# A change to a kernel

A Trainium2 kernel in raw Bass. Each change is traced through the code before it is run; then its result is given, and at the end why.

## The inputs

The reference program's inputs, by name, type and shape:

~~~text
x: float32 [16, 112, 256]
ctx_1024: float32 [16, 375, 256]
L0_attn_wq: float32 [256, 64]
L0_attn_bq: float32 [64]
L0_attn_wk: float32 [256, 64]
L0_attn_bk: float32 [64]
L0_attn_wv: float32 [256, 64]
L0_attn_bv: float32 [64]
L0_attn_wo: float32 [64, 256]
L0_attn_bo: float32 [256]
L0_xattn_Wqkv: float32 [256, 768]
L0_xattn_bqkv: float32 [768]
L0_xattn_Wqkv_aux: float32 [256, 768]
L0_xattn_bqkv_aux: float32 [768]
L0_xattn_Wo: float32 [256, 256]
L0_xattn_bo: float32 [256]
L0_xattn_g: float32 [16]
L0_ffn_W_exp: float32 [256, 1024]
L0_ffn_b_exp: float32 [1024]
L0_ffn_up_weights: float32 [10, 512, 2, 2]
L0_ffn_up_bias: float32 [1024]
L0_ffn_down_weights: float32 [10, 512, 2, 2]
L0_ffn_W_con: float32 [1024, 256]
L0_ffn_b_con: float32 [256]
L0_ffn_down_bias: float32 [256]
L1_attn_qkv_w: float32 [768, 256]
L1_attn_out_w: float32 [256, 256]
L1_xattn_W_q: float32 [256, 256]
L1_xattn_W_kv: float32 [256, 512]
L1_ffn_w_gate: float32 [704, 256]
L1_ffn_w_up: float32 [704, 256]
L1_ffn_w_down: float32 [256, 704]
~~~

## The kernel

This version passes the check below. Parts that the changes do not touch are left out, as marked.

~~~python
from contextlib import ExitStack
import concourse.bass as bass
from concourse import mybir
F32 = mybir.dt.float32
BF16 = mybir.dt.bfloat16
I32 = mybir.dt.int32
ACT = mybir.ActivationFunctionType
ALU = mybir.AluOpType
AX = mybir.AxisListType
B, T, D = 16, 112, 256
TC, KT = 375, 125
NK = TC // KT
KD = D // 128
G = 4
NG = B // G
H, HD = 16, 16
HS = 64
HID = 1024
NHT = HID // 128
FF = 704
BLK = 16
# ... lines 22 to 25 left out
CHB = -(-3 * FF * D // 128 // BLK // NCH)
EXPONENT = 0x7F800000
# ... lines 28 to 34 stand in the diff
    def __call__(self, name):
# ... lines 36 to 38 left out
def bcast(ap, dim, n):
    shape = list(ap.shape)
    shape.insert(dim, n)
    return ap.unsqueeze(dim).broadcast_to(shape)
def build(nc, a, c, out):
    with ExitStack() as ctx:
        def sb(name, shape, dt=F32):
            return ctx.enter_context(nc.sbuf_tensor(name, shape, dt))
# ... lines 47 to 49 left out
        PS = ps("PS", [128, 4, 512])
        PT = ps("PT", [128, 2, 512])
        PO = ps("PO", [128, 2, 512])
        X = sb("X", [T, B, D])
        ident = sb("ident", [128, 128])
        identb = sb("identb", [T, T], BF16)
        causal = sb("causal", [T, T])
        causalb = sb("causalb", [T, T], BF16)
        headsum = sb("headsum", [128, 128])
        rope = sb("rope", [T, 2, HD])
        a_wqk = sb("a_wqk", [128, KD, 2, HS])
# ... lines 61 to 66 stand in the diff
        x_wa = sb("x_wa", [128, KD, 2 * D])
        x_wo = sb("x_wo", [128, KD, D])
        x_bqk = sb("x_bqk", [128, 2, KD])
# ... lines 70 to 73 left out
        x_g = sb("x_g", [KT, H])
        x_gate = sb("x_gate", [KT, 2, H])
        pmask = sb("pmask", [128, 8])
        x_kb = sb("x_kb", [128, 2, KD, 2])
        x_qb = sb("x_qb", [128, KD, 2])
        f_up = sb("f_up", [128, KD, HID])
        f_turned = sb("f_turned", [128, KD, HID])
# ... lines 81 to 87 left out
        ln_less = sb("ln_less", [T, 2])
        f_down = sb("f_down", [128, NHT, D])
# ... lines 90 to 98 left out
        m_wgu = (f_up[:, :, 0:FF], f_down[:].rearrange("p t d -> p (t d)")[:, 0:KD * FF].rearrange("p (k n) -> p k n", k=KD))
# ... lines 100 to 102 left out
        stats = sb("stats", [T, G, 6])
# ... lines 104 to 109 stand in the diff
        tick_g = sb("tick_g", [1, 5])
        eps_ln = sb("eps_ln", [128, 1])
        eps_rms = sb("eps_rms", [128, 1])
        qT = sb("qT", [128, KD, 4 * T])
        kT = sb("kT", [128, KD, T + TC])
# ... lines 115 to 119 left out
        negmax = sb("negmax", [T, H, 2])
        sums = sb("sums", [T, 2, 2, H])
        rden = sb("rden", [T, 2, H])
# ... lines 123 to 126 left out
        big = sb("big", [128, 9232])
# ... lines 128 to 134 left out
        def ln_vector(v, n, src, w, nb, dst=None):
            ln_measure(v, n, src, w, nb)
            ln_apply(v, n, src, w, nb, dst)
        def ln_measure(v, n, src, w, nb=1):
# ... lines 139 to 146 left out
        def ln_apply(v, n, src, w, nb=1, dst=None):
# ... lines 148 to 151 left out
            last.then_inc(s("ln_xn"), 1)
        def ln_scalar(act, n, w, nb):
            act.wait_ge(s("ln_meanvar"), w + NORMS[n])
            act.activation(logvar[:, 0:nb], meanvar[:, 0:nb, 1], ACT.Ln,
                           bias=eps_ln[0:T, :]).then_inc(s("ln_logvar"), 1)
            act.wait_ge(s("ln_logvar"), w + NORMS[n])
            act.activation(rstd[:, 0:nb], logvar[:, 0:nb], ACT.Exp,
                           scale=-0.5).then_inc(s("ln_rstd"), 1)
# ... lines 160 to 299 stand in the diff
                sp.wait_ge(s(read), b * each + at)
                sp.dma_start(ctxn[:], ctx_tiles[b + 1]).then_inc(s("ctx"), 16)
        def rounds(engine, body):
# ... lines 303 to 310 left out
        NB2 = NK + 1
# ... lines 312 to 320 left out
        rd2 = sums[:].rearrange("p a b h -> p (a b h)")[:, 0:16].rearrange("p (e w r) -> p e w r", e=2, w=2)
        F0, F1 = PT[:, 0, :], PT[:, 1, :]
        def has(b):
            return not isinstance(b, int) or 0 <= b < B
# ... lines 325 to 333 stand in the diff
            for r in range(B - 1, B + 2):
                body(r, r % 2)
        def halves(i):
            return ((0, 1), (2, 3)) if i % 2 == 0 else ((2, 3), (0, 1))
        def p2_tensor(pe):
# ... lines 339 to 393 left out
            def maxima(b, m):
                for e in range(2):
                    last = pe.transpose(F1[:, e * T:(e + 1) * T], nm2[:, m, e, :, :].rearrange("p r x -> p (r x)"), ident[0:T, 0:T])
                last.then_inc(s("x_nt"), 1)
            def turned(b, m):
                at_least(pe, "x_oev", b * 2 + (m + 1))
                for j in range(4):
                    last = pe.transpose((F0, F1)[m][0:T, j * 128:(j + 1) * 128], oT2[:, m, j, :], ident[:])
                last.then_inc(s("x_tr"), 1)
# ... lines 403 to 409 left out
            def body(r, par):
# ... lines 411 to 490 left out
                if has(r - 2):
# ... lines 492 to 495 left out
                    for k in range(KD):
# ... lines 497 to 503 stand in the diff
                if not has(r - 1):
# ... lines 505 to 507 left out
                act.activation(prob2[:, e, g:g + 2, :, :].rearrange("p r c q -> p r (c q)"), PS[0:KT, g:g + 2, 0:NB2 * T],
                               ACT.Exp).then_inc(s("x_probs"), 1)
            def sums_out(b, m):
                act.wait_ge(s("x_pv"), b * 4 + (2 * m + 2))
                act.activation(oT2[:, m, :, :].rearrange("p j t -> p (j t)"), PO[:, 0, 0:4 * T], ACT.Copy).then_inc(s("x_oev"), 1)
            def queries_keys(b, par, m):
                act.wait_ge(s("x_qk"), b * 2 + (m + 1))
                for e in range(2):
                    last = act.activation(qe[par][:, m, e, :], PH[:, 0:T], ACT.Identity,
                                          scale=pmask[:, 2 + e:3 + e], bias=x_qb[:, m, e:e + 1])
# ... lines 518 to 527 left out
            def body(r, par):
# ... lines 529 to 541 left out
                if has(r - 3):
                    act.activation(xnall[0:T, r - 3, :], X[:, r - 3, :], ACT.Identity, scale=rstd[:, 0:1],
                                   bias=ln_less[:, 1:2]).then_inc(s("ln_xn"), 1)
# ... lines 545 to 548 left out
                if has(r + 1):
                    for f in range(2):
                        act.wait_ge(s("x_ctr"), r * 2 + (f + 3))
                        act.activation(ctxT[:, f, :], (F0, F1)[f][:, 0:TC], ACT.Copy).then_inc(s("x_ctxT"), 1)
                exponentials(r, 6)
                if has(r + 1):
                    queries_keys(r + 1, 1 - par, 0)
# ... lines 556 to 567 stand in the diff
                if not has(r):
                    return
                v.wait_ge(s("x_unit"), r * NU + (i + 1))
                for part, (lo, hi) in enumerate(((0, T), (T, T + TC))):
                    last = v.tensor_reduce(nm2[:, m, e, g:g + 2, 16 * (1 - e) + part], PS[0:T, g:g + 2, lo:hi], AX.X,
                                           ALU.max, negate=True)
                last.then_inc(s("x_max"), 1)
            def shifted(b, par, m):
                v.wait_ge(s("x_nt"), b * 2 + (m + 1))
                q = qe[par][:, m, :, :].rearrange("p e t -> p (e t)")
                v.tensor_tensor(q, F1[:, 0:2 * T], q, ALU.add).then_inc(s("x_qm"), 1)
# ... lines 579 to 589 left out
            def body(r, par):
# ... lines 591 to 626 left out
                if has(r - 2):
                    v.wait_ge(s("x_op"), r - 1)
                    v.wait_ge(s("x_xb"), r - 1)
                    v.tensor_tensor(X[:, r - 2, :], PH[0:T, 0:D], X[:, r - 2, :], ALU.add).then_inc(s("x_x"), 1)
                    v.wait_ge(s("x_x"), r - 1)
                    v.memset(tick_v[:, 1:2], 0.0)
                    if has(r - 3):
# ... lines 634 to 642 stand in the diff
            for w in range(2):
                for m in range(KD):
# ... lines 645 to 657 stand in the diff
            fold.load(0)
# ... lines 659 to 669 stand in the diff
            for i in range(B, NF):
                fold.stage(i)
        def p3_tensor(pe):
            pe.wait_ge(s("f_ready"), 1)
            def inputs(g):
                pe.wait_ge(s("f_xs"), g + 1)
                for k in range(KD):
                    for j in range(G):
                        last = pe.transpose(PT[:, k, j * T:(j + 1) * T], xn[:, j, k * 128:(k + 1) * 128],
                                            ident[0:T, 0:T])
                last.then_inc(s("f_tr"), 1)
# ... lines 681 to 734 left out
            def turned(g):
                v.wait_ge(s("f_tr"), g + 2)
                v.tensor_copy(xnT[:], PT[:, :, 0:G * T]).then_inc(s("f_xnT"), 1)
# ... lines 738 to 796 left out
            def weighted(vals):
                for m in range(KD):
                    for e in range(2):
                        j = 2 * m + e
                        for g in range(4):
                            last = pe.matmul(SUM4[32 * g:32 * g + HD + 1, j * T:(j + 1) * T], vals[0:T, NK, 8 * m + 2 * g + e, :],
                                             prob4[:, g, j, :], start=True, stop=True)
                last.then_inc(s("r_pv"), 1)
            def turned():
                for j in range(4):
                    last = pe.transpose(TURN4[0:T, j * 128:(j + 1) * 128], oT4[:, j * T:(j + 1) * T], ident[:])
                last.then_inc(s("r_tr"), 1)
# ... lines 809 to 964 left out
        BANK_A, BANK_B = PT[:, 0, :], PT[:, 1, :]
        STEPS5 = ((0, 1), (2, 3), (4, 5))
        def p5_tensor(pe):
            def scores(q, k, j):
                for at, n in enumerate(STEPS5[j]):
                    m, t = n // NK, n % NK
                    for r in range(4):
                        rows = slice(32 * r, 32 * r + 32)
                        last = pe.matmul(PS[0:KT, r, at * 2 * T:(at + 1) * 2 * T], k[rows, m, T + t * KT:T + (t + 1) * KT],
                                         q[rows, m, :, :].rearrange("p e t -> p (e t)"), start=True, stop=True)
                last.then_inc(s("c_scores"), 1)
            def weighted(v, j):
                for n in STEPS5[j]:
                    m, t = n // NK, n % NK
                    for g in range(2):
                        for c in range(4):
                            at = (2 * m + g) * T
                            h = 4 * g + c
                            last = pe.matmul(PO[32 * c:32 * c + HD + 1, 0, at:at + T], v[:, t, 8 * m + h, :],
                                             prob5[:, n, h // 2, h % 2 * T:(h % 2 + 1) * T],
                                             start=n == 0 and g == 0, stop=t == NK - 1, skip_group_check=True)
                last.then_inc(s("c_pv"), 1)
# ... lines 987 to 1000 left out
            def turned(r):
                pe.wait_ge(s("c_oT"), r - 1)
                for g in range(4):
                    last = pe.transpose(PO[0:T, 0, g * 128:(g + 1) * 128], oT5[:, g * T:(g + 1) * T], ident[:])
                last.then_inc(s("c_back"), 1)
# ... lines 1006 to 1155 left out
            def body(b, q, first=False):
                if not first:
                    gp.wait_ge(s("c_xtr"), b)
                    take_wait(gp)
                gp.tensor_copy(xn[:, 0, :], xnall[0:T, b, :]).then_inc(s("c_xs"), 1)
                for m in range(KD):
                    gp.wait_ge(s("c_q"), b * 2 + (m + 1))
                    gp.tensor_tensor(q[:, m, :, :], bcast(qT[:, m, 0:T], 1, 2), bcast(pmask[:, 2:4], 2, T),
                                     ALU.mult).then_inc(s("c_qm"), 1)
# ... lines 1165 to 1235 left out
            def body(b, ahead=True):
                gate(b + 1)
                up(b + 1, 0)
                turn(b)
                up(b + 1, 1)
                if ahead:
                    tokens(b + 2)
                down(b)
# ... lines 1244 to 1267 left out
            def body(b, ahead=True):
                gate(b + 1)
                turn(b)
                if ahead:
                    act.wait_ge(s("m_u"), b * 2 + 4)
                    tokens(b + 2)
# ... lines 1274 to 1324 left out
        raw_r = big[:, 0:8 * D].rearrange("p (m d) -> p m d", m=8)
# ... lines 1326 to 1329 left out
        swork = [big[:, 4096 + i * CHB * BLK:4096 + (i + 1) * CHB * BLK] for i in range(2)]
        class Fold:
            def __init__(self, gp):
                self.gp, self.done = gp, 0
# ... lines 1334 to 1340 stand in the diff
                self.done += 1
# ... lines 1342 to 1379 left out
            def column(self):
                gp = self.gp
                gp.wait_ge(s("ld_col"), 16 * (NHT + 4))
                for k in range(3):
                    old, new = (f_col, f_hb) if k % 2 == 0 else (f_hb, f_col)
                    pairs = [(lo, lo | 1 << k) for lo in range(NHT) if not lo >> k & 1]
                    for q, ab in enumerate(pairs):
                        for r in range(2):
                            for col in range(2):
                                co = f_high[:, k, q, 2 * r + col:2 * r + col + 1]
                                self.step((new, f_colp)[col][:, ab[r]:ab[r] + 1], old[:, ab[col]:ab[col] + 1], co, ALU.mult)
                    self.settle()
                    self.step(new[:], new[:], f_colp[:], ALU.add)
                    self.settle()
# ... lines 1394 to 1411 stand in the diff
            for t in range(NHT):
                for k in range(KD):
                    last = pe.transpose(PS[:, t // 2, (t % 2) * D + k * 128:(t % 2) * D + (k + 1) * 128],
                                        f_turned[:, k, t * 128:(t + 1) * 128], ident[:])
            last.then_inc(s("f_back"), 1)
        def back_scalar(act):
            act.wait_ge(s("f_back"), 1)
            act.activation(f_down[:].rearrange("p t d -> p (t d)"), PS[:].rearrange("p b n -> p (b n)"),
                           ACT.Copy).then_inc(s("f_ready"), 1)
        def setup_loads_1(sp):
            sp.dma_start(f_down[:], a["L0_ffn_W_con"].rearrange("(t p) n -> p t n", p=128)).then_inc(s("ld_con"), 16)
# ... lines 1423 to 1439 left out
        def loads_3(sp):
# ... lines 1441 to 1443 left out
            gate, up = a["L1_ffn_w_gate"], a["L1_ffn_w_up"]
            for dst, src in ((gu[:, 0:n // 128, :], gate[0:n].rearrange("(t p) d -> p t d", p=128)),
                             (gu[0:FF - n, n // 128, :], gate[n:FF]),
                             (gu[FF - n:128, n // 128, :], up[0:n + 128 - FF]),
# ... lines 1448 to 1460 stand in the diff
            pe.wait_ge(s("c_x"), B)
            for k in range(KD):
# ... lines 1463 to 1468 left out
                if k == 0:
                    for t in range(NTD):
                        n = min(128, FF - t * 128)
                        for m in range(2):
                            dst = (PT[0:n, t // 2, :] if t < 4 else PO[0:n, 0, :])[:, (t % 2) * D + m * 128:(t % 2) * D + (m + 1) * 128]
# ... lines 1474 to 1483 left out
        def p6_weights_vector(v):
            v.wait_ge(s("m_wtr"), 2)
            v.tensor_copy(m_wd[:, 0:4, :], PT[:].rearrange("p b (t n) -> p (b t) n", n=D))
# ... lines 1487 to 1494 stand in the diff
            last.then_inc(s("r_wcopy"), 1)
            v.wait_ge(s("r_wcopy"), 1)
            v.wait_ge(s("ld_r"), 64)
            v.tensor_copy(c_wk[:], raw_kv[:].rearrange("p k (n e) -> p k n e", e=2)[:, :, :, 0])
            v.tensor_copy(c_wv[:], raw_kv[:].rearrange("p k (n e) -> p k n e", e=2)[:, :, :, 1]).then_inc(s("w_done"), 1)
            v.memset(m_flat[:, 3 * FF * D // 128:], 0.0).then_inc(s("w_done"), 1)
        PH = PO[:, 1, :]
        Xg = X[:].rearrange("p (g j) d -> p g j d", j=G)
# ... lines 1503 to 1510 stand in the diff
        NCONST, NW = 5, 10
        block = ctx.enter_context(nc.Block())
        @block.sync
        def _(sp):
# ... lines 1515 to 1528 stand in the diff
                for i in range(2):
                    sp.dma_start(x_bqk[:, i, :], a["L0_xattn_bqkv"][i * D:(i + 1) * D].rearrange("(m p) -> p m", p=128)).then_inc(s("ld_w"), 16)
                sp.dma_start(x_bka[:], a["L0_xattn_bqkv_aux"][D:2 * D].rearrange("(m p) -> p m", p=128)).then_inc(s("ld_w"), 16)
                sp.dma_start(x_bv[:], a["L0_xattn_bqkv"][2 * D:3 * D].partition_broadcast(T)).then_inc(s("ld_w"), 16)
                sp.dma_start(x_bva[:], a["L0_xattn_bqkv_aux"][2 * D:3 * D].partition_broadcast(KT)).then_inc(s("ld_w"), 16)
                sp.dma_start(x_bo[:], a["L0_xattn_bo"].partition_broadcast(T)).then_inc(s("ld_w"), 16)
                sp.dma_start(x_g[:], a["L0_xattn_g"].partition_broadcast(KT)).then_inc(s("ld_w"), 16)
# ... lines 1536 to 1542 left out
            for lo, hi in OUT:
                sp.wait_ge(s("m_x"), hi + 1)
                sp.dma_start(out[lo:hi].rearrange("b t d -> t b d"), X[:, lo:hi, :]).then_inc(s("stored"), 16)
            sp.wait_ge(s("stored"), 16 * len(OUT))
        @block.gpsimd
        def _(gp):
            gp.memset(tick_g[:], 0.0).then_inc(s("tick"), 1)
            gp.wait_ge(s("tick"), 1)
# ... lines 1551 to 1557 stand in the diff
            gp.wait_ge(s("ld_f"), 16 * 2)
            gp.tensor_tensor(f_bo[:], f_bo[:], f_bd[:], ALU.add).then_inc(s("f_bias"), 1)
# ... lines 1560 to 1563 left out
            p5_gpsimd(gp)
# ... lines 1565 to 1578 stand in the diff
            p5_scalar(act)
# ... lines 1580 to 1583 left out
        def _(v):
            v.memset(eps_ln[:], LN_EPS).then_inc(s("consts"), 1)
            v.memset(tick_a[:], 0.0)
# ... lines 1587 to 1604 stand in the diff
            p4_vector(v)
# ... lines 1606 to 1608 left out
            p6_weights_vector(v)
# ... lines 1610 to 1621 stand in the diff
            p4_tensor(pe)
# ... lines 1623 to 1639 left out
    sign = np.where(np.arange(HD) % 2 == 0, -1, 1).astype(np.float32)
    c["rope"] = np.stack([np.cos(wide), np.sin(wide) * sign], 1).astype(np.float32)
    return c
def kernel(**inputs):
# ... lines 1644 to 1648 left out
    arrays, args, consts = {}, {}, {}
    for name, value in inputs.items():
        v = _np.ascontiguousarray(value)
        arrays[f"in_{name}"] = v
        args[name] = nc.dram_tensor(f"in_{name}", v.shape, _mybir.dt.from_np(v.dtype), kind="ExternalInput").ap()
    for name, v in constants().items():
        arrays[f"const_{name}"] = v
        consts[name] = nc.dram_tensor(f"const_{name}", v.shape, _mybir.dt.from_np(v.dtype), kind="ExternalInput").ap()
# ... lines 1657 to 1660 left out
~~~

## The check

Each version is built for the chip and then run in the instruction-level simulator with its race detector on. The run must end, and the outputs must be finite and agree with the reference within bounds. A version can fail by a data race, a semaphore race, a deadlock, NaN or inf, wrong values, a read of memory that it has not written, or a refusal by the build. The simulator fills memory that was never written with NaN and refuses most reads of bytes that still belong to an earlier tile.

## Change 1, to the kernel above

~~~diff
--- before.py
+++ after.py
@@ -28,7 +28,7 @@
 ROUND = 0.75 * 2.0 ** 23
 BELOW = 1.0 - 2.0 ** -22
 OUT = ((0, 6), (6, 11), (11, 14), (14, 16))
-NORMS = {"a": 0, "x": NG, "f": 2 * NG, "r": 2 * NG + B, "c": 3 * NG + B, "m": 3 * NG + 2 * B}
+NORMS = {"f": NG, "r": NG + B, "c": 2 * NG + B, "m": 2 * NG + 2 * B}
 class Sems:
     def __init__(self, nc, ctx):
         self.nc, self.ctx, self.made = nc, ctx, {}
@@ -61,6 +61,7 @@
         a_wv = sb("a_wv", [128, KD, HS])
         a_wo = sb("a_wo", [HS, D])
         a_bqk = sb("a_bqk", [HS, 2])
+        a_bqs = sb("a_bqs", [HS, 1])
         a_bv = sb("a_bv", [T, HS])
         a_bo = sb("a_bo", [T, D])
         x_w = sb("x_w", [128, KD, 3 * D])
@@ -104,6 +105,11 @@
         meanvar = sb("meanvar", [T, G, 2])
         logvar = sb("logvar", [T, G])
         rstd = sb("rstd", [T, G])
+        n_stats = sb("n_stats", [T, G, 6])
+        n_meanvar = sb("n_meanvar", [T, G, 2])
+        n_logvar = sb("n_logvar", [T, G])
+        n_rstd = sb("n_rstd", [T, G])
+        y_less = sb("y_less", [T, G])
         xn = sb("xn", [T, G, D])
         xnT = sb("xnT", [128, KD, G * T])
         tick_v = sb("tick_v", [1, 3])
@@ -160,140 +166,236 @@
         def ln_shift(act, n, w):
             act.wait_ge(s("ln_rstd"), w + NORMS[n])
             act.activation(ln_less[:, 0:1], rstd[:, 0:1], ACT.Copy, scale=-1.0).then_inc(s("ln_less"), 1)
-            act.wait_ge(s("ln_less"), w * 2 - 1)
+            act.wait_ge(s("ln_less"), w * 2 + (NG - 1))
             act.activation(ln_less[:, 1:2], meanvar[:, 0, 0:1], ACT.Copy, scale=ln_less[:, 0:1]).then_inc(s("ln_less"), 1)
-            act.wait_ge(s("ln_less"), w * 2)
+            act.wait_ge(s("ln_less"), w * 2 + NG)
             act.activation(tick_a[:, 0:1], tick_a[:, 1:2], ACT.Copy)
-        def ln_tensor(pe, count, nb, src=xn):
-            pe.wait_ge(s("ln_xn"), count)
-            for k in range(KD):
-                for j in range(nb):
-                    last = pe.transpose(PS[:, k, j * T:(j + 1) * T], src[:, j, k * 128:(k + 1) * 128],
-                                        ident[0:T, 0:T])
-            last.then_inc(s("ln_tr"), 1)
-        def ln_copy(act, n, w, nb):
-            act.wait_ge(s("ln_tr"), w)
-            act.activation(xnT[:, :, 0:nb * T], PS[:, 0:KD, 0:nb * T], ACT.Copy).then_inc(s("ln_xnT"), 1)
         def take_wait(gp, at=0):
             gp.tensor_tensor(tick_g[:, at:at + 1], tick_g[:, 3:4], tick_g[:, 4:5], ALU.add)
-        def norm_a(g):
-            return g + 1 if isinstance(g, int) and g < 2 else g * 2 - 1
-        def groups(engine, body, between=None):
-            for g in range(NG):
-                body(g, norm_a(g + 1) if g + 1 < NG else None, norm_a(g + 1) + 1 if 0 < g < NG - 1 else 2 * NG - 1 if g else None)
-                if between and g == NG - 2:
-                    between(engine)
+        def ours(g):
+            return 0 <= g < NG
         def p1_vector(v):
-            def norm_next(g, w):
-                ln_vector(v, "a", lambda j: Xg[:, g, j, :], w, G)
-            def norm_last(g, w):
-                v.wait_ge(s("a_x"), g + 1)
-                v.memset(tick_v[:, 1:2], 0.0)
-                ln_vector(v, "a", lambda j: Xg[:, g, j, :], w, G, dst=lambda j: xnallg[:, g, j, :])
-            def body(g, w_next, w_last):
-                w = g + 1
-                v.wait_ge(s("a_qkv"), w)
-                v.tensor_scalar(kT[0:HS, 0, 0:G * T], PS[0:HS, 3, 0:G * T], a_bqk[:, 1:2], None,
-                                ALU.add).then_inc(s("a_k"), 1)
-                v.tensor_tensor(p1v, PO[0:T, 0, 0:G * HS].rearrange("p (j h) -> p j h", j=G),
-                                bcast(a_bv[:], 1, G), ALU.add).then_inc(s("a_v"), 1)
-                v.wait_ge(s("a_scores"), w)
-                v.scalar_tensor_tensor(out=p1s, in0=PT[0:T, 0, 0:G * T].rearrange("p (j k) -> p j k", j=G),
-                                       scalar=HS ** -0.5, in1=bcast(causal[:], 1, G),
-                                       op0=ALU.mult, op1=ALU.add).then_inc(s("a_masked"), 1)
-                v.wait_ge(s("a_masked"), w)
-                v.tensor_reduce(negmax[:, 0:G, 0], p1s, AX.X, ALU.max, negate=True).then_inc(s("a_max"), 1)
-                v.wait_ge(s("a_probs"), w)
-                v.reciprocal(rden[:, 0, 0:G], sums[:, 0, 0, 0:G]).then_inc(s("a_rden"), 1)
-                if w_next is not None:
-                    if isinstance(g, int):
-                        v.wait_ge(s("ld_x"), 16)
-                    norm_next(g + 1, w_next)
-                if w_last is not None:
-                    norm_last(g - 1, w_last)
-                v.wait_ge(s("a_rden"), w)
-                v.wait_ge(s("a_out"), w)
-                v.wait_ge(s("a_xb"), w)
+            def norm_in(g):
                 for j in range(G):
-                    last = v.scalar_tensor_tensor(out=Xg[:, g, j, :], in0=PS[0:T, j // 2, (j % 2) * D:(j % 2 + 1) * D],
+                    last = v.bn_stats(n_stats[:, j, :], Xg[:, g, j, :])
+                last.then_inc(s("n_measured"), 1)
+                v.wait_ge(s("n_measured"), 2 * g + 1)
+                v.memset(tick_v[:, 0:1], 0.0)
+                for j in range(G):
+                    last = v.bn_aggr(n_meanvar[:, j, :], n_stats[:, j, :])
+                last.then_inc(s("n_measured"), 1)
+                v.wait_ge(s("n_scale"), 2 * g + 2)
+                for j in range(G):
+                    last = v.tensor_scalar(xnallg[:, g, j, :], Xg[:, g, j, :], n_meanvar[:, j, 0:1], n_rstd[:, j:j + 1],
+                                           ALU.subtract, ALU.mult)
+                last.then_inc(s("n_xn"), 1)
+            def residual(g):
+                v.wait_ge(s("a_rden"), g + 1)
+                v.wait_ge(s("a_xb"), g + 1)
+                v.wait_ge(s("a_out"), g + 1)
+                for j in range(G):
+                    last = v.scalar_tensor_tensor(out=Xg[:, g, j, :], in0=PO[0:T, j // 2, (j % 2) * D:(j % 2 + 1) * D],
                                                   scalar=rden[:, 0, j:j + 1], in1=Xg[:, g, j, :],
                                                   op0=ALU.mult, op1=ALU.add)
                 last.then_inc(s("a_x"), 1)
-            norm_next(0, 1)
-            groups(v, body)
-            norm_last(NG - 1, 2 * NG)
+            def norm_out(g):
+                v.wait_ge(s("a_x"), g + 1)
+                v.memset(tick_v[:, 1:2], 0.0)
+                for j in range(G):
+                    last = v.bn_stats(stats[:, j, :], Xg[:, g, j, :])
+                last.then_inc(s("ln_stats"), 1)
+                v.wait_ge(s("ln_stats"), g + 1)
+                v.memset(tick_v[:, 0:1], 0.0)
+                for j in range(G):
+                    last = v.bn_aggr(meanvar[:, j, :], stats[:, j, :])
+                last.then_inc(s("ln_meanvar"), 1)
+            def shift_out(g):
+                v.wait_ge(s("ln_rstd"), g + 1)
+                if g > 0:
+                    v.wait_ge(s("ln_xn"), g)
+                v.scalar_tensor_tensor(out=y_less[:], in0=meanvar[:, :, 0], scalar=-1.0, in1=rstd[:],
+                                       op0=ALU.mult, op1=ALU.mult).then_inc(s("ln_less"), 1)
+            def heads(g):
+                v.wait_ge(s("a_qkv"), g + 1)
+                v.tensor_scalar(kT[0:HS, 0, 0:G * T], PS[0:HS, 3, 0:G * T], a_bqk[:, 1:2], None,
+                                ALU.add).then_inc(s("a_k"), 1)
+                v.tensor_tensor(p1v[g % 2], PO[0:T, 0, 0:G * HS].rearrange("p (j h) -> p j h", j=G),
+                                bcast(a_bv[:], 1, G), ALU.add).then_inc(s("a_v"), 1)
+            def denominators(g):
+                v.wait_ge(s("a_probs"), g + 1)
+                v.reciprocal(rden[:, 0, 0:G], sums[:, 0, 0, 0:G]).then_inc(s("a_rden"), 1)
+            def maxima(g):
+                v.wait_ge(s("a_scores"), g + 1)
+                v.tensor_reduce(negmax[:, 0:G, 0], PT[0:T, 0, 0:G * T].rearrange("p (j k) -> p j k", j=G), AX.X,
+                                ALU.max, negate=True).then_inc(s("a_max"), 1)
+            norm_in(0)
+            v.wait_ge(s("ld_c"), 16 * NCONST)
+            v.tensor_copy(identb[:], ident[0:T, 0:T]).then_inc(s("consts"), 1)
+            v.tensor_scalar(causalb[:], causal[:], 1e19, None, ALU.mult).then_inc(s("consts"), 1)
+            v.wait_ge(s("ld_x1"), 16)
+            norm_in(1)
+            v.wait_ge(s("ld_a"), 16 * 4)
+            for g in range(NG + 1):
+                if g < 2:
+                    norm_in(g + 2)
+                if ours(g - 2):
+                    residual(g - 2)
+                    norm_out(g - 2)
+                if ours(g):
+                    heads(g)
+                if ours(g - 1):
+                    denominators(g - 1)
+                if ours(g):
+                    maxima(g)
+                if ours(g - 2):
+                    shift_out(g - 2)
+            weights_vector(v)
+            p2_tables(v)
+            residual(NG - 1)
+            v.memset(PS[96:128, :, NK * T:NB2 * T], 0.0)
+            v.memset(PO[:, 0, :], 0.0).then_inc(s("x_tables"), 1)
+            return norm_out, shift_out
         def p1_gpsimd(gp):
             fold = Fold(gp)
             for g in range(NG):
-                gp.wait_ge(s("ln_xn"), norm_a(g))
+                gp.wait_ge(s("n_xn"), g + 1)
                 gp.tensor_tensor(Xg[:, g, :, :], Xg[:, g, :, :], bcast(a_bo[:], 1, G), ALU.add).then_inc(s("a_xb"), 1)
-                if g == 0:
+                if g == 1:
                     fold.row()
             return fold
         def p1_scalar(act):
-            def body(g, w_next, w_last):
-                w = g + 1
-                ln_copy(act, "a", w, G)
-                act.wait_ge(s("a_qkv"), w)
-                act.activation(qT[0:HS, 0, 0:G * T], PS[0:HS, 2, 0:G * T], ACT.Identity,
-                               bias=a_bqk[:, 0:1]).then_inc(s("a_q"), 1)
-                act.wait_ge(s("a_max"), w)
+            def norm_in(g):
+                act.wait_ge(s("n_measured"), 2 * g + 2)
+                act.activation(n_logvar[:], n_meanvar[:, :, 1], ACT.Ln, bias=eps_ln[0:T, :]).then_inc(s("n_scale"), 1)
+                act.wait_ge(s("n_scale"), 2 * g + 1)
+                act.activation(n_rstd[:], n_logvar[:], ACT.Exp, scale=-0.5).then_inc(s("n_scale"), 1)
+            def norm_out(g):
+                act.wait_ge(s("ln_meanvar"), g + 1)
+                act.activation(logvar[:], meanvar[:, :, 1], ACT.Ln, bias=eps_ln[0:T, :]).then_inc(s("ln_logvar"), 1)
+                act.wait_ge(s("ln_logvar"), g + 1)
+                act.activation(rstd[:], logvar[:], ACT.Exp, scale=-0.5).then_inc(s("ln_rstd"), 1)
+            def apply_out(g):
+                act.wait_ge(s("ln_less"), g + 1)
                 for j in range(G):
-                    last = act.activation(p1p[:, j, :], p1s[:, j, :], ACT.Exp, bias=negmax[:, j, 0:1],
-                                          accum_out=sums[:, 0, 0, j:j + 1])
-                last.then_inc(s("a_probs"), 1)
-                act.wait_ge(s("a_ptr"), w)
-                act.activation(p1pT, PT[0:T, 1, 0:G * T], ACT.Copy).then_inc(s("a_pT"), 1)
-                if w_next is not None:
-                    ln_scalar(act, "a", w_next, G)
-                act.wait_ge(s("a_z"), w)
-                act.activation(p1z, PO[0:HS, 1, 0:G * T], ACT.Copy).then_inc(s("a_zT"), 1)
-                if w_last is not None:
-                    ln_scalar(act, "a", w_last, G)
-            ln_scalar(act, "a", 1, G)
-            groups(act, body, turn_scalar)
-            ln_scalar(act, "a", 2 * NG, G)
+                    last = act.activation(xnallg[:, g, j, :], Xg[:, g, j, :], ACT.Identity, scale=rstd[:, j:j + 1],
+                                          bias=y_less[:, j:j + 1])
+                last.then_inc(s("ln_xn"), 1)
+            def turned_in(g):
+                act.wait_ge(s("n_tr"), g + 1)
+                act.activation(xnT[:], PS[:, 0:KD, 0:G * T], ACT.Copy).then_inc(s("n_xnT"), 1)
+            norm_in(0)
+            act.wait_ge(s("ld_qkv"), 16 * 5)
+            act.activation(a_bqs[:], a_bqk[:, 0:1], ACT.Copy, scale=HS ** -0.5).then_inc(s("gate"), 1)
+            turned_in(0)
+            norm_in(1)
+            act.wait_ge(s("gate"), 1)
+            for g in range(NG + 1):
+                if g < 2:
+                    norm_in(g + 2)
+                if ours(g - 2) and ours(g):
+                    turn_scalar(act, g - 2)
+                if ours(g):
+                    act.wait_ge(s("a_qkv"), g + 1)
+                    act.activation(qT[0:HS, 0, 0:G * T], PS[0:HS, 2, 0:G * T], ACT.Identity, scale=HS ** -0.5,
+                                   bias=a_bqs[:]).then_inc(s("a_q"), 1)
+                if ours(g - 1):
+                    act.wait_ge(s("a_ptr"), g)
+                    act.activation(p1pT, PT[0:T, 1, 0:G * T], ACT.Copy).then_inc(s("a_pT"), 1)
+                if ours(g - 2):
+                    norm_out(g - 2)
+                if ours(g - 1):
+                    act.wait_ge(s("a_z"), g)
+                    act.activation(p1z, PO[0:HS, 1, 0:G * T], ACT.Copy).then_inc(s("a_zT"), 1)
+                if ours(g + 1):
+                    turned_in(g + 1)
+                if ours(g):
+                    act.wait_ge(s("a_max"), g + 1)
+                    for j in range(G):
+                        last = act.activation(p1p[:, j, :], PT[0:T, 0, j * T:(j + 1) * T], ACT.Exp, bias=negmax[:, j, 0:1],
+                                              accum_out=sums[:, 0, 0, j:j + 1])
+                    last.then_inc(s("a_probs"), 1)
+                if ours(g - 2):
+                    apply_out(g - 2)
+            return norm_out, apply_out
         def p1_tensor(pe):
-            def body(g):
-                w = g + 1
-                if g > 0:
-                    pe.wait_ge(s("a_x"), g)
-                ln_tensor(pe, norm_a(g), G)
-                pe.wait_ge(s("ln_xnT"), w)
+            def inputs(g):
+                pe.wait_ge(s("n_xn"), g + 1)
+                for k in range(KD):
+                    for j in range(G):
+                        last = pe.transpose(PS[:, k, j * T:(j + 1) * T], xnallg[:, g, j, k * 128:(k + 1) * 128], ident[0:T, 0:T])
+                last.then_inc(s("n_tr"), 1)
+            def projections(g):
+                pe.wait_ge(s("n_xnT"), g + 1)
                 for i in range(2):
                     for k in range(KD):
                         pe.matmul(PS[0:HS, 2 + i, 0:G * T], a_wqk[:, k, i, :], xnT[:, k, :],
                                   start=k == 0, stop=k == KD - 1)
+                if ours(g - 1):
+                    pe.wait_ge(s("a_v"), g)
+                if ours(g - 2):
+                    pe.wait_ge(s("a_x"), g - 1)
                 for j in range(G):
                     for k in range(KD):
                         last = pe.matmul(PO[0:T, 0, j * HS:(j + 1) * HS], xnT[:, k, j * T:(j + 1) * T],
                                          a_wv[:, k, :], start=k == 0, stop=k == KD - 1)
                 last.then_inc(s("a_qkv"), 1)
-                pe.wait_ge(s("a_q"), w)
-                pe.wait_ge(s("a_k"), w)
-                for j in range(G):
-                    last = pe.matmul(PT[0:T, 0, j * T:(j + 1) * T], qT[0:HS, 0, j * T:(j + 1) * T],
-                                     kT[0:HS, 0, j * T:(j + 1) * T], start=True, stop=True)
-                last.then_inc(s("a_scores"), 1)
-                pe.wait_ge(s("a_probs"), w)
+            def turned(g):
+                pe.wait_ge(s("a_probs"), g + 1)
                 for j in range(G):
                     last = pe.transpose(PT[0:T, 1, j * T:(j + 1) * T], p1p[:, j, :], ident[0:T, 0:T])
                 last.then_inc(s("a_ptr"), 1)
-                pe.wait_ge(s("a_pT"), w)
-                pe.wait_ge(s("a_v"), w)
+            def scores(g):
+                pe.wait_ge(s("a_q"), g + 1)
+                pe.wait_ge(s("a_k"), g + 1)
+                pe.matmul(PT[0:T, 0, 0:G * T].rearrange("p (j n) -> p j n", j=G), identb[:], bcast(causalb[:], 1, G),
+                          start=True, stop=False, skip_group_check=True)
                 for j in range(G):
-                    last = pe.matmul(PO[0:HS, 1, j * T:(j + 1) * T], p1v[:, j, :],
+                    last = pe.matmul(PT[0:T, 0, j * T:(j + 1) * T], qT[0:HS, 0, j * T:(j + 1) * T],
+                                     kT[0:HS, 0, j * T:(j + 1) * T], start=False, stop=j == G - 1, skip_group_check=True)
+                last.then_inc(s("a_scores"), 1)
+            def weighted(g):
+                pe.wait_ge(s("a_pT"), g + 1)
+                pe.wait_ge(s("a_v"), g + 1)
+                if g > 0:
+                    pe.wait_ge(s("a_x"), g)
+                for j in range(G):
+                    last = pe.matmul(PO[0:HS, 1, j * T:(j + 1) * T], p1v[g % 2][:, j, :],
                                      p1pT[:, j * T:(j + 1) * T], start=True, stop=True)
                 last.then_inc(s("a_z"), 1)
-                pe.wait_ge(s("a_zT"), w)
+            def output(g):
+                pe.wait_ge(s("a_zT"), g + 1)
+                pe.wait_ge(s("a_v"), min(g + 2, NG))
                 for j in range(G):
-                    last = pe.matmul(PS[0:T, j // 2, (j % 2) * D:(j % 2 + 1) * D],
+                    last = pe.matmul(PO[0:T, j // 2, (j % 2) * D:(j % 2 + 1) * D],
                                      p1z[:, j * T:(j + 1) * T], a_wo[:], start=True, stop=True)
                 last.then_inc(s("a_out"), 1)
-            for g in range(NG):
-                body(g)
-                if g == NG - 2:
-                    turn_tensor(pe)
+            inputs(0)
+            pe.wait_ge(s("ld_qkv"), 16 * 5)
+            pe.wait_ge(s("consts"), 5)
+            for g in range(NG + 1):
+                if ours(g):
+                    if g >= 2:
+                        pe.wait_ge(s("n_xnT"), g + 1)
+                        turn_tensor(pe, g - 2)
+                    projections(g)
+                if ours(g - 1):
+                    turned(g - 1)
+                if ours(g):
+                    scores(g)
+                else:
+                    weights_tensor(pe, 0)
+                if ours(g - 1):
+                    weighted(g - 1)
+                if ours(g + 1):
+                    if g >= 2:
+                        pe.wait_ge(s("f_turned"), 2 * (g - 1))
+                    inputs(g + 1)
+                elif not ours(g):
+                    weights_tensor(pe, 1)
+                if ours(g - 1):
+                    if g == 1:
+                        pe.wait_ge(s("ld_a"), 16 * 4)
+                    output(g - 1)
         ctx_tiles = a["ctx_1024"].rearrange("b (k p) d -> b p k d", p=KT)
         def ctx_load(sp, read, each, at):
             with sp.Fori(0, B - 1, 1) as b:
@@ -325,9 +427,11 @@
         def at_least(engine, name, n):
             if not isinstance(n, int) or n > 0:
                 engine.wait_ge(s(name), n)
-        def rounds2(engine, body):
+        def rounds2(engine, body, after_first=None):
             for r in range(-1, 3):
                 body(r, r % 2)
+                if r < 0 and after_first:
+                    after_first()
             with engine.Fori(0, (B - 4) // 2, 1) as c:
                 body(c * 2 + 3, 1)
                 body(c * 2 + 4, 0)
@@ -497,7 +601,7 @@
                         last = pe.matmul(PH[0:T, 0:D], oT[:, k, :], x_wo[:, k, :], start=k == 0, stop=k == KD - 1)
                     last.then_inc(s("x_op"), 1)
             rounds2(pe, body)
-        def p2_scalar(act):
+        def p2_scalar(act, norm_out, apply_out):
             def exponentials(r, i):
                 m, e = i // 4, i // 2 % 2
                 g = halves(i)[0][0]
@@ -556,12 +660,15 @@
                 exponentials(r, 7)
                 if has(r + 1):
                     context_keys(r + 1, 1 - par, 0)
-            rounds2(act, body)
+            def last_norm():
+                norm_out(NG - 1)
+                apply_out(NG - 1)
+            rounds2(act, body, last_norm)
             ln_scalar(act, "f", B, 1)
             ln_shift(act, "f", B)
             act.activation(xnall[0:T, B - 1, :], X[:, B - 1, :], ACT.Identity, scale=rstd[:, 0:1],
                            bias=ln_less[:, 1:2]).then_inc(s("ln_xn"), 1)
-        def p2_vector(v):
+        def p2_vector(v, norm_out, shift_out):
             def maxima(r, i):
                 m, e = i // 4, i // 2 % 2
                 g = halves(i)[1][0]
@@ -634,9 +741,17 @@
                         v.wait_ge(s("ln_xn"), r - 2 + NORMS["f"])
                         v.memset(tick_v[:, 2:3], 0.0)
                     ln_measure(v, "f", lambda j: X[:, r - 2, :], r - 1)
-            v.memset(PS[96:128, :, NK * T:NB2 * T], 0.0)
+            def last_norm():
+                norm_out(NG - 1)
+                shift_out(NG - 1)
+            v.wait_ge(s("x_tables"), 1)
+            rounds2(v, body, last_norm)
+        def p2_tables(v):
+            v.wait_ge(s("gate"), 3)
+            v.tensor_scalar(x_gate[:], x_gate[:], 1.0, 1e30, ALU.add, ALU.min).then_inc(s("gate"), 1)
+            v.wait_ge(s("w_done"), 2)
+            v.wait_ge(s("gate"), 4)
             v.memset(nm2, 0.0)
-            v.memset(PO[:, 0, :], 0.0)
             for vals in vals2:
                 v.tensor_copy(vals[:, 0:NK, :, HD], bcast(x_gate[:, 1, :], 1, NK))
                 v.tensor_copy(vals[0:T, NK, :, HD], x_gate[0:T, 0, :])
@@ -645,13 +760,9 @@
                     v.scalar_tensor_tensor(out=x_kb[:, w, m, :], in0=pmask[:, 0:2], scalar=x_bqk[:, 1, m:m + 1] if w == 0 else x_bka[:, m:m + 1],
                                            in1=pmask[:, 4 + 2 * w:6 + 2 * w], op0=ALU.mult, op1=ALU.add)
             for m in range(KD):
-                last = v.tensor_scalar(x_qb[:, m, :], pmask[:, 2:4], x_bqk[:, 0, m:m + 1], None, ALU.mult)
-            last.then_inc(s("x_tables"), 1)
-            v.wait_ge(s("x_tables"), 1)
-            rounds2(v, body)
+                v.tensor_scalar(x_qb[:, m, :], pmask[:, 2:4], x_bqk[:, 0, m:m + 1], None, ALU.mult)
         def p2_gpsimd(gp, fold):
-            gp.wait_ge(s("ln_xn"), 1 + NORMS["x"])
-            gp.wait_ge(s("a_x"), NG)
+            gp.wait_ge(s("ln_xn"), 1)
             for b in range(2):
                 gp.tensor_copy(xn[:, b, :], xnall[0:T, b, :]).then_inc(s("x_xs"), 1)
                 gp.tensor_tensor(X[:, b, :], X[:, b, :], x_bo[:], ALU.add).then_inc(s("x_xb"), 1)
@@ -659,11 +770,12 @@
             fold.load(1)
             fold.column()
             gp.wait_ge(s("x_tables"), 1)
-            gp.wait_ge(s("ln_xn"), NG + NORMS["x"])
             for i in range(2):
                 fold.stage(i)
             for b in range(2, B):
                 gp.wait_ge(s("x_xtr"), b - 1)
+                if b % G == 0:
+                    gp.wait_ge(s("ln_xn"), b // G + 1)
                 gp.tensor_copy(xn[:, b % 2, :], xnall[0:T, b, :]).then_inc(s("x_xs"), 1)
                 gp.tensor_tensor(X[:, b, :], X[:, b, :], x_bo[:], ALU.add).then_inc(s("x_xb"), 1)
                 fold.stage(b)
@@ -1334,7 +1446,7 @@
             def load(self, i):
                 src = a["L0_ffn_up_weights"][i] if i < NST else a["L0_ffn_down_weights"][NF - 1 - i]
                 if i == 0:
-                    self.gp.wait_ge(s("f_turned"), 2)
+                    self.gp.wait_ge(s("f_turned"), 4)
                 self.gp.dma_start(f_coefs[i % 2], src.partition_broadcast(128).rearrange("p n r c -> p n (r c)")).then_inc(
                     s("f_coef%d" % (i % 2)), 16)
             def step(self, out, in0, in1, op):
@@ -1394,18 +1506,14 @@
                 self.step(f_hb[:], f_hb[:], f_upb[:], ALU.add)
                 self.settle()
                 gp.sem_inc(s("f_hb"), 1)
-        def turn_tensor(pe):
+        def turn_tensor(pe, k):
             pe.wait_ge(s("ld_con"), 16)
-            for k in range(KD):
-                for t in range(NHT):
-                    bank = PS[:, 2 + t // 4, :] if k == 0 else PT[:, t // 4, :]
-                    last = pe.transpose(bank[:, (t % 4) * 128:(t % 4 + 1) * 128], f_down[:, t, k * 128:(k + 1) * 128], ident[:])
-                last.then_inc(s("f_turn"), 1)
-        def turn_scalar(act):
-            act.wait_ge(s("f_turn"), 1)
-            act.activation(f_turned[:, 0, :], PS[:, 2:4, :].rearrange("p b n -> p (b n)"), ACT.Copy).then_inc(s("f_turned"), 1)
-            act.wait_ge(s("f_turn"), 2)
-            act.activation(f_turned[:, 1, :], PT[:].rearrange("p b n -> p (b n)"), ACT.Copy).then_inc(s("f_turned"), 1)
+            for t in range(NHT):
+                last = pe.transpose(PS[:, t // 4, (t % 4) * 128:(t % 4 + 1) * 128], f_down[:, t, k * 128:(k + 1) * 128], ident[:])
+            last.then_inc(s("f_turned"), 1)
+        def turn_scalar(act, k):
+            act.wait_ge(s("f_turned"), 2 * k + 1)
+            act.activation(f_turned[:, k, :], PS[:, 0:2, :].rearrange("p b n -> p (b n)"), ACT.Copy).then_inc(s("f_turned"), 1)
         def back_tensor(pe):
             pe.wait_ge(s("folded"), 1)
             pe.wait_ge(s("x_probs"), B * NU)
@@ -1448,13 +1556,12 @@
                              (gu[:, n // 128 + 1:, :], up[n + 128 - FF:FF].rearrange("(t p) d -> p t d", p=128)),
                              (raw_d, a["L1_ffn_w_down"].rearrange("(m p) k -> p m k", p=128))):
                 sp.dma_start(dst, src).then_inc(s("ld_d"), 16)
-        def weights_tensor(pe):
+        def weights_tensor(pe, k):
             pe.wait_ge(s("ld_r"), 64)
-            pe.wait_ge(s("a_x"), NG)
-            for k in range(KD):
-                for m in range(8):
-                    last = pe.transpose(PS[:, 2 * k + m // 4, (m % 4) * 128:(m % 4 + 1) * 128],
-                                        raw_r[:, m, k * 128:(k + 1) * 128], ident[:])
+            pe.wait_ge(s("f_turned"), 4)
+            for m in range(8):
+                last = pe.transpose(PS[:, 2 * k + m // 4, (m % 4) * 128:(m % 4 + 1) * 128],
+                                    raw_r[:, m, k * 128:(k + 1) * 128], ident[:])
             last.then_inc(s("r_wtr"), 1)
         def p6_weights_tensor(pe):
             pe.wait_ge(s("m_wq"), NCH * NQX)
@@ -1487,8 +1594,8 @@
             v.tensor_copy(m_wd[:, 4, :], PO[:, 0, 0:D])
             v.tensor_copy(m_wd[0:64, 5, :], PO[0:64, 0, D:2 * D]).then_inc(s("m_wdcopy"), 1)
         def weights_vector(v):
-            v.wait_ge(s("r_wtr"), 1)
             for k in range(KD):
+                v.wait_ge(s("r_wtr"), k + 1)
                 v.tensor_copy(r_w[:, k, 0:512], PS[:, 2 * k, :])
                 v.tensor_copy(r_w[:, k, 512:768], PS[:, 2 * k + 1, 0:256])
                 last = v.tensor_copy(r_wo[:, k, :], PS[:, 2 * k + 1, 256:512])
@@ -1503,8 +1610,7 @@
         xnallg = xnall[0:T].rearrange("p (g j) d -> p g j d", j=G)
         hT = big[:, 0:NHT * G * T].rearrange("p (t q) -> p t q", t=NHT)
         sq = sb("sq", [128, KD, T + TC])
-        p1v = big[0:T, 2048:2048 + G * HS].rearrange("p (j h) -> p j h", j=G)
-        p1s = big[0:T, 2304:2304 + G * T].rearrange("p (j k) -> p j k", j=G)
+        p1v = [big[0:T, i:i + G * HS].rearrange("p (j h) -> p j h", j=G) for i in (2048, 2048 + G * HS)]
         p1p = big[0:T, 2752:2752 + G * T].rearrange("p (j k) -> p j k", j=G)
         p1pT = big[0:T, 3200:3200 + G * T]
         p1z = big[0:HS, 3648:3648 + G * T]
@@ -1515,14 +1621,15 @@
             with nc.allow_non_contiguous_dma(reason="small biases, feature on partition"):
                 sp.dma_start(X[:, 0:G, :], a["x"][0:G].rearrange("b t d -> t b d")).then_inc(s("ld_x0"), 16)
                 for i, n in enumerate(("wq", "wk")):
-                    sp.dma_start(a_wqk[:, :, i, :], a["L0_attn_" + n].rearrange("(k p) h -> p k h", p=128)).then_inc(s("ld_a"), 16)
-                sp.dma_start(a_wv[:], a["L0_attn_wv"].rearrange("(k p) h -> p k h", p=128)).then_inc(s("ld_a"), 16)
+                    sp.dma_start(a_wqk[:, :, i, :], a["L0_attn_" + n].rearrange("(k p) h -> p k h", p=128)).then_inc(s("ld_qkv"), 16)
+                sp.dma_start(a_wv[:], a["L0_attn_wv"].rearrange("(k p) h -> p k h", p=128)).then_inc(s("ld_qkv"), 16)
+                for i, n in enumerate(("bq", "bk")):
+                    sp.dma_start(a_bqk[:, i:i + 1], a["L0_attn_" + n].unsqueeze(1)).then_inc(s("ld_qkv"), 16)
+                sp.dma_start(X[:, G:2 * G, :], a["x"][G:2 * G].rearrange("b t d -> t b d")).then_inc(s("ld_x1"), 16)
+                sp.dma_start(a_bv[:], a["L0_attn_bv"].partition_broadcast(T)).then_inc(s("ld_a"), 16)
                 sp.dma_start(a_wo[:], a["L0_attn_wo"]).then_inc(s("ld_a"), 16)
-                sp.dma_start(a_bqk[:, 0:1], a["L0_attn_bq"].unsqueeze(1)).then_inc(s("ld_a"), 16)
-                sp.dma_start(a_bqk[:, 1:2], a["L0_attn_bk"].unsqueeze(1)).then_inc(s("ld_a"), 16)
-                sp.dma_start(a_bv[:], a["L0_attn_bv"].partition_broadcast(T)).then_inc(s("ld_a"), 16)
                 sp.dma_start(a_bo[:], a["L0_attn_bo"].partition_broadcast(T)).then_inc(s("ld_a"), 16)
-                sp.dma_start(X[:, G:B, :], a["x"][G:B].rearrange("b t d -> t b d")).then_inc(s("ld_x"), 16)
+                sp.dma_start(X[:, 2 * G:B, :], a["x"][2 * G:B].rearrange("b t d -> t b d")).then_inc(s("ld_a"), 16)
                 setup_loads_1(sp)
                 for t, src in ((x_w, a["L0_xattn_Wqkv"]), (x_wa, a["L0_xattn_Wqkv_aux"][:, D:3 * D]), (x_wo, a["L0_xattn_Wo"])):
                     sp.dma_start(t[:], src.rearrange("(k p) n -> p k n", p=128)).then_inc(s("ld_w"), 16)
@@ -1551,7 +1658,7 @@
             for t, n in ((pmask, "pmask"), (ident, "ident"), (causal, "causal"), (headsum, "headsum")):
                 gp.dma_start(t[:], c[n]).then_inc(s("ld_c"), 16)
             gp.dma_start(rope[:], c["rope"]).then_inc(s("ld_c"), 16)
-            gp.wait_ge(s("ld_a"), 16 * 8)
+            gp.wait_ge(s("ld_a"), 16 * 4)
             gp.wait_ge(s("ld_c"), 16 * NCONST)
             fold = p1_gpsimd(gp)
             gp.wait_ge(s("ld_w"), 16 * NW)
@@ -1565,14 +1672,13 @@
             p6_gpsimd(gp)
         @block.scalar
         def _(act):
-            act.wait_ge(s("ld_a"), 16 * 8)
             act.wait_ge(s("consts"), 3)
             act.preload_act_table_set("natural_log_exp_and_others")
-            p1_scalar(act)
+            norm_out, apply_out = p1_scalar(act)
             act.wait_ge(s("ld_w"), 16 * NW)
             for i, sign in enumerate((1.0, -1.0)):
-                act.activation(x_gate[:, i, :], x_g[:], ACT.Exp, scale=sign).then_inc(s("gate_exp"), 1)
-            p2_scalar(act)
+                act.activation(x_gate[:, i, :], x_g[:], ACT.Exp, scale=sign).then_inc(s("gate"), 1)
+            p2_scalar(act, norm_out, apply_out)
             back_scalar(act)
             p3_scalar(act)
             p4_scalar(act)
@@ -1587,18 +1693,8 @@
             v.memset(eps_rms[:], RMS_EPS).then_inc(s("consts"), 1)
             v.memset(PT[:], 0.0).then_inc(s("consts"), 1)
             v.wait_ge(s("ld_x0"), 16)
-            v.wait_ge(s("ld_a"), 16 * 8)
-            v.wait_ge(s("ld_c"), 16 * NCONST)
-            v.tensor_copy(identb[:], ident[0:T, 0:T]).then_inc(s("consts"), 1)
-            v.tensor_scalar(causalb[:], causal[:], 1e19, None, ALU.mult).then_inc(s("consts"), 1)
-            p1_vector(v)
-            v.wait_ge(s("a_x"), NG)
-            weights_vector(v)
-            v.wait_ge(s("gate_exp"), 2)
-            v.tensor_scalar(x_gate[:], x_gate[:], 1.0, 1e30, ALU.add, ALU.min).then_inc(s("gate"), 1)
-            v.wait_ge(s("w_done"), 2)
-            v.wait_ge(s("gate"), 1)
-            p2_vector(v)
+            norm_out, shift_out = p1_vector(v)
+            p2_vector(v, norm_out, shift_out)
             v.wait_ge(s("x_x"), B)
             p3_vector(v)
             v.wait_ge(s("f_x"), B)
@@ -1610,12 +1706,11 @@
             p6_vector(v)
         @block.tensor
         def _(pe):
-            pe.wait_ge(s("ld_a"), 16 * 8)
             pe.wait_ge(s("ld_c"), 16 * NCONST)
-            pe.wait_ge(s("consts"), 5)
+            pe.wait_ge(s("consts"), 3)
             p1_tensor(pe)
-            weights_tensor(pe)
             pe.wait_ge(s("ld_w"), 16 * NW)
+            pe.wait_ge(s("a_x"), NG)
             p2_tensor(pe)
             back_tensor(pe)
             p3_tensor(pe)
~~~

### Trace

1. Hunks in order.
- NORMS: "a" and "x" go; f=4, r=20, c=24, m=40.
- New SBUF: a_bqs, n_stats, n_meanvar, n_logvar, n_rstd, y_less, all small.
- ln_shift: `ln_less` waits become w*2+3 and w*2+4. ln_tensor, ln_copy, norm_a and groups are removed.
- Phase 1 is rewritten on all engines. New semaphores include n_measured, n_scale, n_xn, n_tr, n_xnT.
- rounds2 gains after_first, which carries the last output norm. p2_tables is split out.
- turn_tensor/turn_scalar go per k through PS 0-1, both counting on `f_turned`.
- weights_tensor goes per k. p1v is doubled and p1s dropped. Loads are regrouped into ld_qkv, ld_x1, ld_a. "gate" replaces "gate_exp".

2. Counts of ln_*. Phase 1 gives ln_stats, ln_meanvar, ln_logvar, ln_rstd and ln_xn NG=4 increments, one per output norm. `NORMS["f"]`=4 matches. For ln_less, four phase 1 increments precede ln_shift w=1, whose first increment makes 5; its wait is 2+3=5, then 6=2+4. At w=16 they are 35 and 36. This closes.

3. Loads. ld_qkv has wq, wk, wv, bq, bk = 5, and waits are 16*5. ld_a has bv, wo, bo, x[8:16] = 4, and waits are 16*4. ld_x0 and ld_x1 have one each. Vector waits ld_x1 before norm_in(1) and ld_a before norm_in(2). The bias a_bqk[:,1:2] is read by vector in heads(0), with no ld_qkv wait on vector, but after a_qkv>=1, raised by PE, which waited ld_qkv>=80. a_bv is covered by ld_a>=64. GpSimd waits ld_a. `output(0)` reads a_wo at g==1 after `ld_a`.

4. consts. Vector makes eps_ln (1), presumably eps_rms (2), PT memset (3), identb (4), causalb (5). PE waits 3, then inputs(0), then 5. Scalar waits 3. inputs(0) writes PS, needs n_xn>=1 and ident by ld_c. Vector itself waits ld_c before identb. This closes.

5. Input norm by hand. norm_in(g) on vector: stats make n_measured 2g+1, aggregates 2g+2. Scalar waits 2g+2, Ln makes n_scale 2g+1, Exp makes 2g+2. Vector waits 2g+2 and raises n_xn to g+1. Does norm_in(1) overwrite n_stats before the bn_aggr of group 0 read it? Vector waited n_scale>=2, which follows n_measured 2. Is n_rstd rewritten while vector still reads it for group 0? Scalar waits n_measured>=4, whose vector instructions are later in the queue; the last tensor_scalar of group 0 has completed by strict order, but the chain is indirect: the increment of a later instruction on an in-order queue. VectorE is strict FIFO, so the wait on that later increment shows the read is finished.

6. Deadlock walk, g=0.
- Vector: norm_in(0), norm_in(1), norm_in(2), heads(0), maxima(0).
- Scalar: norm_in(0), a_bqs, turned_in(0), norm_in(1), norm_in(2), qT(0), turned_in(1), exp(0).
- PE: inputs(0), projections(0), scores(0), inputs(1).
- Scores(0) needs a_q and a_k; inputs(1) needs n_xn>=2. Exp(0) waits a_max. No cycle.

g=1.
- Vector: norm_in(3), heads(1), denominators(0), maxima(1).
- Scalar: norm_in(3), qT(1), pT(0), z(0), turned_in(2), exp(1).
- PE: projections(1), turned(0), scores(1), weighted(0), inputs(2), output(0).
- Heads(1) needs only a_qkv; scores(1) needs a_q and a_k. z(0) follows weighted(0). Live.

g=2.
- Vector: residual(0), norm_out(0), heads(2), denominators(1), maxima(2), shift_out(0).
- Scalar: turn_scalar(0), qT(2), pT(1), norm_out(0), z(1), turned_in(3), exp(2), apply_out(0).
- PE: n_xnT>=3, turn_tensor(0), projections(2), turned(1), scores(2), weighted(1), f_turned>=2, inputs(3), output(1).
- Projections(2) waits a_x>=1, from residual(0), which needs output(0). Live.

g=3.
- Vector: residual(1), norm_out(1), heads(3), denominators(2), maxima(3), shift_out(1).
- PE: n_xnT>=4, turn_tensor(1), projections(3) (a_x>=2), turned(2), scores(3), weighted(2), output(2).
- `ours(4)` is false and `not ours(3)` is false, so nothing comes between weighted and output.

g=4.
- PE: turned(3), weights_tensor(0), weighted(3) (a_x>=3), weights_tensor(1), output(3).
- Vector: residual(2), norm_out(2), denominators(3), shift_out(2), weights_vector, p2_tables, residual(3).
- Scalar: pT(3), norm_out(2), z(3), apply_out(2), then the gates.
- p2_tables needs gate>=3: a_bqs plus two Exps. The Exps need ld_w only. Live.

7. PS banks. inputs(g+1) writes PS 0-1 after the earlier xnT copy. Is PS 0-1 free? inputs(1) follows PE's n_xnT>=1 wait in projections(0); inputs(3) follows f_turned>=2. turn_tensor(0) waits n_xnT>=3; turn_tensor(1) waits n_xnT>=4. PS 2-3: projections(1) overwrites them after scores(0) waited a_q and a_k. weights_tensor(0) writes PS 0-1 after f_turned>=4. weights_tensor(1) writes PS 2-3 after scores(3). Each closes. xnT: turned_in(1) rewrites xnT while projections(0) may read; scalar passed a_qkv>=1 first. Closed.

8. f_turned parity. turn_tensor(0) gives 1, scalar waits 1, gives 2; PE waits f_turned>=2 before inputs(3); turn_tensor(1) gives 3; scalar waits 3, gives 4. A race would need PE's 3 before scalar's 2, which the wait excludes. Fold.load waits 4 before writing its coefficients, and fold.load(0) comes in p2_gpsimd; ln_xn>=1 is there too.

9. PT banks. PT0: scores(g+1) overwrites PT0 after turned(g) waited a_probs>=g+1, which follows both maxima(g) and the Exps. PT1: turned(g+1) rewrites after weighted(g) waited a_pT. Scores: the causal matmul is start=True over 448 columns with T=112 partitions; M=112 clears four quadrants. The q·k matmuls with start=False add. identb·causalb sends causal×1e19; this mask is already used elsewhere, with its sign and magnitude in unseen constants. The `bcast(causalb)` moving operand is a [112,4,112] step-0 pattern, 448 columns, bf16 both sides. qT/kT are fp32 in the same group. The query side is scaled by HS**-0.5 and its bias is pre-scaled in a_bqs: (q+b)/8. Right.

10. PO banks. PO0 holds v (256 columns) and PO 0-1 holds the output (4×256); PO1 holds z. projections(g) writes PO0 columns 0-255 after a_v>=g and, for g>=2, a_x>=g-1. For g=1, output(0) comes later. projections(2) follows a_x>=1. output(g) writes PO0 while vector may still read v of group g+1: it waits a_v>=min(g+2,4), and writes PO1 after a_zT>=g+1. weighted(g) writes PO1 after a_x>=g. output(1) at g=2 waits a_v>=3 and a_zT>=2. Closed.

11. p1v, p1p, sums, rden, negmax. p1v[g%2] for group 2 is written by heads(2) while weighted(0) may read p1v[0]; residual(0) on vector waited a_out>=1, later than weighted(0). p1v spans 2048-2560, p1p 2752-3200. sums: exp(g+1) overwrites sums after scalar waits a_max>=g+2, by maxima(g+1), which is queued behind denominators(g). For g=1: denominators(0) then maxima(1). rden(g) is read by residual(g), one trip after denominators(g), and before denominators(g+1): at g=2 residual(0) precedes denominators(1). negmax: maxima(1) rewrites what exp(0) reads, but denominators(0) waited a_probs>=1. p1p: exp(1) rewrites while turned(0) reads; scalar waited a_ptr>=1. p1pT: pT(1) against weighted(0): scalar passed a_z>=1. p1z: z(1) against output(0) reading p1z: at g=2 scalar waits a_z>=2, by weighted(1), which waited a_x>=1, after output(0). Closed.

12. big overlap. weights_tensor reads raw_r in big[0:2048], below p1v. swork from 4096 is clear of 3648+448=4096.

13. xnallg. apply_out(g) writes xnallg[g], which inputs(g) read long before. gp's X += bo waits n_xn and residual waits a_xb. Does vector's bn_stats of X finish first? n_xn follows it.

14. norm_out(g+1) rewrites meanvar while apply_out(g) needs only y_less and rstd. rstd(g+1) is written by scalar after its wait on `ln_logvar`, raised by its own Ln, which comes after apply_out(g) in its queue. shift_out(g) reads meanvar before norm_out(g+1), which waits on its own `ln_stats` before it rewrites meanvar. y_less is rewritten after ln_xn>=g. At the last group, scalar runs round -1 first, then norm_out(3) and apply_out(3); vector runs round -1, norm_out(3), shift_out(3), which waits ln_rstd>=4. Round -1 of phase 2 concerns batch 0 only. GpSimd needs ln_xn>=1 for b=0,1, and for b=4, 8, 12 it waits 2, 3, 4. b=4 arrives only after x_xtr>=3. ln_xn>=4 by b=12 exists. GpSimd adds x_bo to X[:, b] after apply_out read that group, by the same wait.

15. Removed waits. GpSimd formerly waited a_x>=NG before phase 2; X for b=0,1 is settled by ln_xn>=1. xn[:, b] is written only by GpSimd now. Does anything in fold.load/column lie in p1 areas? f_coefs' location is unseen, and `fold.row()` already ran at g==1. load(0) now runs after f_turned>=4 and ln_xn>=1 only, while phase 1 still uses big[2048:4096] until output(3). In the old code a_x>=NG preceded load(0). If f_coefs lay in that range it would race; the printed lines put swork at 4096 and raw_r below 2048, and leave f_coefs out.

16. vals2, nm2 and oT2 are also unseen: p2_tables now writes `nm2` and `vals2` before residual(3), hence possibly while PE still runs output(3) on p1z. w_done>=2 covers weights_vector and the raw copies. The author kept only the PS and PO memsets behind residual(3), which are the PSUM overlaps. PO[:,0] and PS memsets follow a_out>=4 and w copies; PS[96:128] was read by weights_vector earlier on the same engine. PE waits a_x>=NG before phase 2. x_tables' single increment is on the last PO memset, queued after the tables.

17. Phase 2 starts on scalar before a_x>=4: round -1 acts after PE's semaphores, and PE waited a_x>=4. x_kb and x_qb are read by scalar there; any wait on x_tables is in left-out lines. Formerly p2_tables also ran after scalar's gate Exps without a printed scalar wait. PE's a_x>=4 now comes from residual(3), which is behind the tables, so scalar's round -1 use, gated by x_qk, is ordered after them.

18. Weighing. All printed counts, banks and queues close. The riskiest new access is the table and coefficient writes before residual(3), whose addresses are not printed; among printed accesses it is output(g) onto PO0, closed by `pe.wait_ge(s("a_v"), min(g + 2, NG))`. The forecast is a pass, with a data race as the main remaining chance.

Verdict before the run: it passes the check (chance of passing: 66 in 100).

### Result

The version failed with a data race.

~~~text
RaceCondition: Single-core race (core 0)
WRITE(PO) without proper synchronization with prior op READ(PO) which is DVE instruction #141, but this WRITE is only synchronized with DVE instructions through #129.
Prior Instruction I-1888 : DVE TensorScalarPtr wait:S[a_out]>=4 out=[dt.float32@X_set+3072:[[4096, 112], [1, 256]]] in=[dt.float32@PO_set:[[1024, 112], [1, 256]], dt.float32@rden_set:[[32, 112], [1, 1]], dt.float32@X_set+3072:[[4096, 112], [1, 256]]] op0=AluOpType.mult reverse0=False op1=AluOpType.add reverse1=False apply_transpose=False is_tensor_scalar_addr=False is_scalar_tensor_tensor=True is_tensor_tensor_scan=False negate_second_output=False 
Current Instruction I-1893 : DVE Memset out=[dt.float32@PO_set:[[1024, 128], [1, 512]]] mode=Const constant=0  update:S[x_tables]++1
~~~

## Why change 1 failed

Another version passed the same check. Against the failing version:

~~~diff
--- before.py
+++ after.py
@@ -253,6 +253,7 @@
             p2_tables(v)
             residual(NG - 1)
             v.memset(PS[96:128, :, NK * T:NB2 * T], 0.0)
+            v.wait_ge(s("a_x"), NG)
             v.memset(PO[:, 0, :], 0.0).then_inc(s("x_tables"), 1)
             return norm_out, shift_out
         def p1_gpsimd(gp):
~~~

The checker's rule, as the message applies it, is that a write needs semaphore synchronization with an earlier read even when both are on DVE. `residual(NG - 1)` reads `PO[0:T, j // 2, ...]`. Its j=0 instruction, the one that waits `S[a_out]>=4`, reads columns 0 to 255 of PO bank 0. Its last instruction raises `a_x` to 4. The vector queue then runs the PS memset and `v.memset(PO[:, 0, :], 0.0)`, 512 columns of the same bank, without waiting on `a_x`. So the memset is synchronized only through DVE #129, while the read is #141.

In the passing kernel `v.wait_ge(s("a_x"), NG)` stood between `p1_vector(v)` and `weights_vector(v)`, ahead of this memset. The change drops it. The repair puts `v.wait_ge(s("a_x"), NG)` directly before the memset, which orders all four reads, so it is a real ordering.

On a chip (not run) only the checker objects. The Trainium skill's VectorE page models a Vector instruction as held until all earlier ones finish when its PSUM output starts in another quadrant than the last one. The preceding memset starts at partition 96 and this one at 0, so it is held. Message and page differ here.

The trace in hindsight. Step 16 went wrong: "PO[:,0] and PS memsets follow a_out>=4". That wait proves PE finished writing PO. It says nothing about vector's own reads in `residual(3)`, which begin after it. The step treated "queued after" on one engine as enough and never paired those reads with the memset.

Step 5 left out the same-engine overwrite of `n_meanvar`. Its conclusion holds, but what orders that overwrite is `v.wait_ge(s("n_measured"), 2 * g + 1)`, a wait on a semaphore vector itself raised by a later instruction. The code waits in the same way elsewhere, as in `v.wait_ge(s("a_x"), g + 1)` in `norm_out`. Step 18 then repeated the error of step 16 in "All printed counts, banks and queues close": the PO memset is printed and does not close.

Step 1 did not list the removed vector wait `v.wait_ge(s("a_x"), NG)`; step 15 noted only GpSimd's. Listing every wait removed from the vector block, then asking what the memsets overwrite now that they directly follow `residual(NG - 1)`, would have shown the pair in printed lines. The doubts about `f_coefs` and `vals2` in steps 15 and 16 concern unprinted addresses. The passing version leaves those writes as they were, and its pass shows no checker fault there.

To carry over. When a change moves an overwrite right behind the same engine's reads of that bank and drops a wait on the reader's own semaphore, pair the two instructions and find a completion wait between them. A wait on the producer's semaphore does not cover the reader, and this checker does not accept queue order between such a read and an overwrite on the same engine.
